# A change to a kernel

A Trainium2 kernel in raw Bass for eight cores. Each change is traced through the code before it is run; then its result is given, and at the end why.

## The inputs

From the reference program:

~~~python
kernel_name = 'mk_prb_d1_jaxref_2048_abe282'
def setup_inputs(seed: int = 0):
    np.random.seed(seed)
    _w = jnp.asarray
    def _L0_attn_setup():
        import jax, jax.numpy as jnp
        import numpy as np
        E, H, KVH, D = (2048, 16, 4, 128)
        HG, R, SYM, VAN = (12, 32, 4, 4)
        BASE = 10000
        EPS = 1e-06
        def _rms_norm(x, w):
            return x * jax.lax.rsqrt(jnp.mean(x * x, axis=-1, keepdims=True) + EPS) * w
        def _rotate_half(x):
            x1, x2 = jnp.split(x, 2, axis=-1)
            return jnp.concatenate([-x2, x1], axis=-1)
        def _rope(q, k):
            S = q.shape[2]
            inv_freq = 1.0 / BASE ** (jnp.arange(0, D, 2, dtype=jnp.float32) / D)
            t = jnp.arange(S, dtype=jnp.float32)
            freqs = jnp.outer(t, inv_freq)
            emb = jnp.concatenate([freqs, freqs], axis=-1)
            cos = jnp.cos(emb)[None, None].astype(q.dtype)
            sin = jnp.sin(emb)[None, None].astype(q.dtype)
            return (q * cos + _rotate_half(q) * sin, k * cos + _rotate_half(k) * sin)
        key = jax.random.key(seed)
        ks = jax.random.split(key, 9)
        B, S = (1, 2048)
        std = 0.02
        return {'x': jax.random.normal(ks[0], (B, S, E), jnp.float32), 'Wq': jax.random.normal(ks[1], (E, E), jnp.float32) * std, 'Wk': jax.random.normal(ks[2], (KVH * D, E), jnp.float32) * std, 'Wv': jax.random.normal(ks[3], (KVH * D, E), jnp.float32) * std, 'Wo': jax.random.normal(ks[4], (E, E), jnp.float32) * std, 'q_norm_w': jnp.ones((D,), jnp.float32), 'k_norm_w': jnp.ones((D,), jnp.float32), 'Wrq': jax.random.normal(ks[5], (HG * R, E), jnp.float32) * 0.01, 'Wrk': jax.random.normal(ks[6], (HG * R, E), jnp.float32) * 0.01, 'graph_scale': jax.random.normal(ks[7], (HG,), jnp.float32) * 0.1}
    _L0_attn_in = _L0_attn_setup()
    def _L0_ffn_setup():
        import jax, jax.numpy as jnp
        import numpy as np
        key = jax.random.key(seed)
        k1, k2, k3, k4, k5 = jax.random.split(key, 5)
        B, L, H, N = (2, 2048, 2048, 8192)
        x = jax.random.normal(k1, (B, L, H), dtype=jnp.float32)
        W0 = jax.random.normal(k2, (N, H), dtype=jnp.float32) * (1.0 / np.sqrt(H))
        bias0 = jax.random.normal(k3, (N,), dtype=jnp.float32) * 0.02
        W1 = jax.random.normal(k4, (H, N), dtype=jnp.float32) * (1.0 / np.sqrt(N))
        bias1 = jax.random.normal(k5, (H,), dtype=jnp.float32) * 0.02
        return {'x': x, 'W0': W0, 'bias0': bias0, 'W1': W1, 'bias1': bias1}
    _L0_ffn_in = _L0_ffn_setup()
    _d = {
        "L0_attn_x": _L0_attn_in["x"],
        "L0_attn_Wq": _L0_attn_in["Wq"],
        "L0_attn_Wk": _L0_attn_in["Wk"],
        "L0_attn_Wv": _L0_attn_in["Wv"],
        "L0_attn_Wo": _L0_attn_in["Wo"],
        "L0_attn_q_norm_w": _L0_attn_in["q_norm_w"],
        "L0_attn_k_norm_w": _L0_attn_in["k_norm_w"],
        "L0_attn_Wrq": _L0_attn_in["Wrq"],
        "L0_attn_Wrk": _L0_attn_in["Wrk"],
        "L0_attn_graph_scale": _L0_attn_in["graph_scale"],
        "L0_ffn_W0": _L0_ffn_in["W0"],
        "L0_ffn_bias0": _L0_ffn_in["bias0"],
        "L0_ffn_W1": _L0_ffn_in["W1"],
        "L0_ffn_bias1": _L0_ffn_in["bias1"],
    }
    _x0 = _d["L0_attn_x"]
    _d["L0_attn_x"] = jax.random.normal(jax.random.fold_in(jax.random.key(seed), 1), (8, 2048, 2048), dtype=_x0.dtype)
    del _x0
    return _d
~~~

## The kernel

This version passes the check below. Parts that the changes do not touch are left out, as marked.

~~~python
import contextlib
import numpy as np
import ml_dtypes
import concourse.bass as bass
import concourse.mybir as mybir
from concourse.bass_utils import run_bass_kernel_spmd
F32 = mybir.dt.float32
BF16 = mybir.dt.bfloat16
AF = mybir.ActivationFunctionType
ALU = mybir.AluOpType
AX = mybir.AxisListType
BFD = ml_dtypes.bfloat16
E = 2048
H = 16
KVH = 4
D = 128
HG = 12
SYM = 4
NEC = 16
WBS = 4
CBS = 8
LAG = 3
O_LAG = 17
INV_SQRT_D = float(1.0 / np.sqrt(np.float32(128.0)))
C_NEGC, C_EPSLN, C_EPSRMS, C_INV_E, C_INV_D, C_HALF, C_ZERO, C_ONE, C_NEGH, C_NEG1 = range(10)
class Use:
    def __init__(self, slot, load, released_by):
        self.slot = slot
        self.load = load
        self.released_by = released_by
def weight_plan(NN):
    load, held, done = [0] * (WBS + 3), [None] * (WBS + 3), {}
    plan = {}
    def use(key, slot):
        load[slot] += 1
        before = held[slot]
        done[key[0]] = done.get(key[0], 0) + 1
        held[slot] = (key[0], done[key[0]])
        plan[key] = Use(slot, 16 * load[slot], before)
# ... lines 40 to 55 left out
def build(S):
    NT = S // 128
    NSC = S // 512
    nc = bass.Bass("TRN2", target_bir_lowering=False)
    d_x = nc.dram_tensor("x", [S, E], F32, kind="ExternalInput").ap()
    d_xT = nc.dram_tensor("xT", [E, S], F32, kind="ExternalInput").ap()
    d_wq = nc.dram_tensor("wq", [H, 128, NEC, 128], F32, kind="ExternalInput").ap()
    d_wk = nc.dram_tensor("wk", [KVH, 128, NEC, 128], F32, kind="ExternalInput").ap()
    d_wv = nc.dram_tensor("wv", [128, 4, 4, 512], F32, kind="ExternalInput").ap()
    d_wrq = nc.dram_tensor("wrq", [3, 128, NEC, 128], F32, kind="ExternalInput").ap()
    d_wrk = nc.dram_tensor("wrk", [3, 128, NEC, 128], F32, kind="ExternalInput").ap()
    d_wo = nc.dram_tensor("wo", [16, 128, NEC, 128], F32, kind="ExternalInput").ap()
    d_w0 = nc.dram_tensor("w0", [64, 128, NEC, 128], F32, kind="ExternalInput").ap()
    d_w1 = nc.dram_tensor("w1", [16, 128, 64, 128], F32, kind="ExternalInput").ap()
    d_qnw = nc.dram_tensor("qnw", [128, 1], F32, kind="ExternalInput").ap()
    d_knw = nc.dram_tensor("knw", [128, 1], F32, kind="ExternalInput").ap()
    d_cos = nc.dram_tensor("costab", [128, S], F32, kind="ExternalInput").ap()
    d_sin = nc.dram_tensor("sintab", [128, S], F32, kind="ExternalInput").ap()
    d_rotm = nc.dram_tensor("rotm", [128, 128], BF16, kind="ExternalInput").ap()
    d_ident = nc.dram_tensor("ident", [128, 128], BF16, kind="ExternalInput").ap()
    d_mask = nc.dram_tensor("maskbuf", [128, 128], BF16, kind="ExternalInput").ap()
    d_gs = nc.dram_tensor("gs2", [128, 3], F32, kind="ExternalInput").ap()
    d_hm = nc.dram_tensor("headmask", [128, 4], F32, kind="ExternalInput").ap()
    d_b0 = nc.dram_tensor("b0r", [128, 64], F32, kind="ExternalInput").ap()
    d_b1 = nc.dram_tensor("b1r", [128, 16], F32, kind="ExternalInput").ap()
    d_cst = nc.dram_tensor("cst", [128, 10], F32, kind="ExternalInput").ap()
    d_onesm = nc.dram_tensor("onesm", [128, 128], BF16, kind="ExternalInput").ap()
    d_y1sp = nc.dram_tensor("y1sp", [E, S], BF16, kind="Internal").ap()
    d_xsp = nc.dram_tensor("xsp", [2, 128, NEC * 512], BF16, kind="Internal").ap()
    d_out = nc.dram_tensor("outT", [E, S], F32, kind="ExternalOutput").ap()
    NN = NSC * H
    KT_O = 0
    V_O = KT_O + 4 * S
    RSQ_O = V_O + NT * 512
    RSK_O = RSQ_O + 3 * S
    QT_O = RSK_O + 3 * S
    AT_O = QT_O + 4 * 512
    P_O = AT_O + 2 * 16 * 512
    WB_O = P_O + 4 * 2048
    TK_O = WB_O + WBS * 2048
    ARENA = 64 * 1024
    XS_O = V_O
    KQSQ_O = P_O
    KRAW_O = P_O + 3 * 512
    KT1_O = P_O + 6 * 512
    KT2_O = P_O + 9 * 512
    KLN_O = P_O + 10 * 512
    KRS_O = P_O + 12 * 512
    plan = weight_plan(NN)
    cx = contextlib.ExitStack()
    EC = cx.enter_context
    xnT = EC(nc.sbuf_tensor("xnT", [128, NEC * S], BF16))
    ar = EC(nc.sbuf_tensor("ar", [128, ARENA], BF16))
    xst = ar[:, XS_O:XS_O + 2 * 4096].bitcast(F32)
    tmp = EC(nc.sbuf_tensor("tmp", [128, 6 * 1024], BF16))
# ... lines 111 to 122 left out
    krs = ar[:, KRS_O:KRS_O + 2048].bitcast(F32)
    klnb = ar[:, KLN_O:KLN_O + 1024].bitcast(F32)
    cstS = EC(nc.sbuf_tensor("cstS", [128, 10], F32))
    qnwS = EC(nc.sbuf_tensor("qnwS", [128, 2], F32))
    knwS = EC(nc.sbuf_tensor("knwS", [128, 1], F32))
    hmS = EC(nc.sbuf_tensor("hmS", [128, 4], F32))
    gsS = EC(nc.sbuf_tensor("gsS", [128, 4], F32))
    b0S = EC(nc.sbuf_tensor("b0S", [128, 64], F32))
    b1S = EC(nc.sbuf_tensor("b1S", [128, 16], F32))
    lnS = EC(nc.sbuf_tensor("lnS", [128, 16], F32))
    rotmS = EC(nc.sbuf_tensor("rotmS", [128, 128], BF16))
    identS = EC(nc.sbuf_tensor("identS", [128, 128], BF16))
    onesmS = EC(nc.sbuf_tensor("onesmS", [128, 128], BF16))
    maskS = EC(nc.sbuf_tensor("maskS", [128, 128], BF16))
    statS = EC(nc.sbuf_tensor("statS", [128, 128], F32))
    scb = [EC(nc.psum_tensor("sc%d" % i, [128, 1024], F32)) for i in range(2)]
    ps = [scb[i // 2][:, i % 2 * 512:(i % 2 + 1) * 512] for i in range(4)]
    ps += [EC(nc.psum_tensor("ps%d" % i, [128, 512], F32))[:, :] for i in range(4, 8)]
    trb = [ps[i].bitcast(BF16) for i in (6, 7)]
    def sem(name):
        return EC(nc.semaphore(name))
# ... lines 144 to 162 left out
    s_gs = sem("gshalf_done")
# ... lines 164 to 173 left out
    s_rev = sem("r_evicted")
    s_vmm = sem("v_matmuls_done")
# ... lines 176 to 182 left out
    s_qt1 = sem("q_cos_product_done")
    s_rot = sem("q_rot_matmul_done")
    s_qt2 = sem("q_sin_product_done")
    s_qT = sem("q_rope_done")
    s_kT = sem("k_rope_done")
    s_z = sem("head_rows_ready")
    s_sc = sem("score_piece_done")
    s_mall = sem("row_max_ready")
    s_max = sem("negated_max_ready")
    s_d = sem("max_step_ready")
    s_exp = sem("exp_done")
    s_w = sem("piece_weights_done")
    s_scl = sem("row_scaled")
# ... lines 196 to 211 left out
    LN_SLOT = {0: 0, 2: 1, 4: 2, 6: 3}
    def xn(ec, t):
        return (t // 512) * NEC * 512 + ec * 512 + t % 512
    def slot_at(slot):
        return WB_O + slot * 2048 if slot < WBS else AT_O + (12288, 8192, 10240)[slot - WBS]
    def tab_at(i):
        return TK_O + i % 2 * 1024
    def pieces(u):
        out = []
        for r in range(2):
            L = 128 * (u // 32 * 4 + u % 2 * 2 + r + 1)
            if L <= 1024:
                out.append((r, 0, L))
            else:
                m = 512 if L <= 1280 else 1024
                out += [(r, 0, m), (r, m, L)]
        return out
    first_piece = [0]
    for u in range(2 * NN):
        first_piece.append(first_piece[-1] + len(pieces(u)))
    def row_len(u, r):
        return 128 * (u // 32 * 4 + u % 2 * 2 + r + 1)
    def p_at(u, r):
        if u < 32:
            return P_O + u % 4 * 1024 + r * 512
        if u < 64:
            return P_O + u % 4 * 2048 + r * 1024
        return u % 4 // 2 * 4096 + r * 2048 + (8192 if u % 2 else P_O)
    def p_in(u):
        return xnT if u >= 64 and u % 2 else ar
    def p_freed(u):
        if u >= 68 or 4 <= u < 32 or 36 <= u < 64:
            return u - 4
        return {32: 29, 33: 31, 64: 61, 66: 63}.get(u)
    def pt_of(v):
        w = row_len(v, 1) * 2 - 128
        if v < 32:
            o = P_O + 4096 + v % 4 * 1024
            return ar[:, o:o + w]
        o = v % 4 * 2048 if v < 64 else v % 2 * 4096
        return xnT[:, o:o + w]
    def pt_freed(v):
        if v >= 64:
            return {64: 62, 65: 64}.get(v, v - 1)
        return v - 3 if v % 32 >= 4 else 0
    def batches(v):
        return (row_len(v, 1) // 128 + 3) // 4
# ... lines 259 to 261 left out
    def by_vector(v, b):
        return v >= 64 and b == 1
    def batch_out(v, b):
        pt = pt_of(v)
        x, y = b * 1024, min(b * 1024 + 1024, row_len(v, 1) * 2 - 128)
        return pt[:, x:y], trb[1][:, 0:y - x]
    def stat(u, i, n=1, step=1):
        o = u % 4 * 32 + i
        return statS[:, o:o + n * step:step]
    def v_bank(tt):
        return ps[tt % 4] if tt < 4 else ps[6]
    def z_at(i):
        return (AT_O + 14336 if i < 16 else WB_O + 6144) + i % 4 * 512
    def z_head(i):
        return i // 16 * H + (i % 16 // 2 if i % 16 < 2 * SYM else i % 16 - SYM)
    def z_first(n):
        return n // H * 16 + (n % H * 2 if n % H < SYM else n % H + SYM)
    def o_bank(o):
        return ps[6] if o < 48 else ps[5 + o % 2]
    def wb(u, i):
        return ar[:, slot_at(u.slot) + i * 128:slot_at(u.slot) + (i + 1) * 128]
    def cring(n):
        return xnT[:, (n + 4) % CBS * 2048:((n + 4) % CBS + 1) * 2048]
    def released(u):
        stage, n = u.released_by
        if stage == "k":
            return s_kr, 30 + n
        if stage == "r":
            return s_kr, 35 + n
        if stage == "v":
            return s_vmm, 16
        return {"q": s_qmm, "o": s_omm}[stage], n
    def xn_half(t, half):
        o = t // 4 * NEC * 512 + half * 8 * 512
        return xnT[:, o:o + 8 * 512].rearrange("p (e t) -> p e t", t=512)[:, :, t % 4 * 128:t % 4 * 128 + 128]
    def ln_at(t):
        return t % 2 * 8
    def ffn_done(n):
        p, r = n // 128, n % 128
        if r < 64:
            return s_w0mm, 2 * (64 * p + r + 1)
        return s_w1blk, 64 * p + r - 63
    def sync_program(e):
        for t in range(NT):
            if t >= 2:
                e.wait_ge(s_norm, t - 1)
            e.dma_start(xst[:, t % 2 * 2048:(t % 2 + 1) * 2048],
                        d_x[t * 128:(t + 1) * 128, :]).then_inc(s_feed[t % 2], 16)
        for half in range(2):
            e.wait_ge(s_xev[half], NT)
        for c in range(2):
            e.dma_start(d_xsp[c, :, :], xnT[:, c * NEC * 512:(c + 1) * NEC * 512]).then_inc(s_xsp, 16)
        def out_tile(n):
            p, eoc, c = n // 32, n % 32 // 2, n % 2
            c += 2 * (1 - p)
            return slice(eoc * 128, (eoc + 1) * 128), slice(c * 512, (c + 1) * 512)
        def store(n):
            r, k = out_tile(n)
            e.wait_ge(s_f2, n + 1)
            e.dma_start(d_out[r, k], fst[:, 512 + n % 2 * 512:1024 + n % 2 * 512]).then_inc(s_out[n % 2], 16)
# ... lines 322 to 340 left out
    def vector_program(e):
        step = 0
        def normalise(t):
# ... lines 344 to 346 left out
            if t >= 2:
                e.wait_ge(s_norm, t - 1)
            e.reduce_sum(lnS[:, a:a + 1], xs, axis=AX.X).then_inc(s_sum, 1)
            e.wait_ge(s_sum, t + 1)
            e.wait_ge(s_sq, t + 1)
            e.tensor_scalar(lnS[:, a + 2:a + 4], lnS[:, a:a + 2], 1.0 / 2048.0, None,
                            ALU.mult).then_inc(s_mom, 1)
            e.wait_ge(s_mom, t + 1)
            e.scalar_tensor_tensor(lnS[:, a + 4:a + 5], lnS[:, a + 2:a + 3], lnS[:, a + 2:a + 3],
                                   lnS[:, a + 3:a + 4], ALU.mult, ALU.subtract).then_inc(s_var, 1)
            e.wait_ge(s_rs, t + 1)
            if t >= 2:
                e.wait_ge(s_xtr, 2 * t - 2)
            e.tensor_scalar(xnr[t % 2], xs, lnS[:, a + 2:a + 3], lnS[:, a + 6:a + 7],
                            ALU.subtract, ALU.mult).then_inc(s_norm, 1)
        def evict_xn(t):
            e.wait_ge(s_xtr, 2 * t + 2)
            e.tensor_copy(xn_half(t, 1), trb[1].rearrange("p (e t) -> p e t", t=128)).then_inc(s_xev[1], 1)
        for t in range(4):
            normalise(t)
            if t:
                evict_xn(t - 1)
        evict_xn(3)
        e.wait_ge(s_const, 160)
        e.tensor_scalar(gsS[:, 3:4], gsS[:, 0:1], 0.5, None, ALU.mult).then_inc(s_gs, 1)
        e.tensor_scalar(qnwS[:, 1:2], qnwS[:, 0:1], INV_SQRT_D, None, ALU.mult).then_inc(s_qw, 1)
        for c in range(NSC):
            for s in range(10):
                if c < NSC - 1 and s in LN_SLOT:
                    normalise(4 * (c + 1) + LN_SLOT[s])
                if c < NSC - 1 and s - 3 in LN_SLOT:
                    evict_xn(4 * (c + 1) + LN_SLOT[s - 3])
                if 2 <= s <= 5:
# ... lines 380 to 387 left out
                    e.scalar_tensor_tensor(ar[:, raw:raw + 512], ps[(10 * c + k) % 4][:, :], knwS[:, 0:1],
                                           krs[:, n % 2 * 512:(n % 2 + 1) * 512],
                                           ALU.mult, ALU.mult).then_inc(s_kraw, 1)
                    e.wait_ge(s_kraw, n + 1)
                    if k == 0:
# ... lines 393 to 395 left out
                    e.tensor_tensor(ar[:, t1:t1 + 512], ar[:, raw:raw + 512],
                                    ar[:, tab_at(c):tab_at(c) + 512], ALU.mult).then_inc(s_kt1, 1)
                if 4 <= s <= 7:
                    k = s - 4
# ... lines 400 to 404 left out
                    e.tensor_tensor(ar[:, KT2_O:KT2_O + 512], ps[5],
                                    ar[:, tab_at(c) + 512:tab_at(c) + 1024],
                                    ALU.mult).then_inc(s_kt2, 1)
                    e.wait_ge(s_kt2, n + 1)
                    e.wait_ge(s_kt1, n + 1)
# ... lines 410 to 412 left out
        def scale_q(n):
            i = 4 + n // 16
            e.wait_ge(s_qrs, n + 1)
            if n:
                e.wait_ge(s_rot, n)
                e.wait_ge(s_qt1, n)
            e.scalar_tensor_tensor(qraw, ps[6], qnwS[:, 1:2], qrs, ALU.mult, ALU.mult).then_inc(s_qraw, 1)
            e.wait_ge(s_qraw, n + 1)
            if n % 16 == 0:
                e.wait_ge(s_tab[i % 2], 32 * (i // 2 + 1))
            if n:
                e.wait_ge(s_qT, n)
            e.tensor_tensor(qt1, qraw, ar[:, tab_at(i):tab_at(i) + 512], ALU.mult).then_inc(s_qt1, 1)
        def rotate_q(n):
            i = 4 + n // 16
            qo = QT_O + n % 4 * 512
            e.wait_ge(s_rot, n + 1)
            if n:
                e.wait_ge(s_qT, n)
            e.tensor_tensor(qt2, ps[5], ar[:, tab_at(i) + 512:tab_at(i) + 1024], ALU.mult).then_inc(s_qt2, 1)
            e.wait_ge(s_qt2, n + 1)
            e.wait_ge(s_qt1, n + 1)
            e.tensor_tensor(ar[:, qo:qo + 512], qt1, qt2, ALU.add).then_inc(s_qT, 1)
        def tiny(ins):
            nonlocal step
            ins.then_inc(s_dve, 1)
            step += 1
            e.wait_ge(s_dve, step)
# ... lines 441 to 453 left out
        def scale_row(u, r):
            L, p, t = row_len(u, r), p_at(u, r), p_in(u)
            m = pieces(u)[2 * r][2] if u >= 64 else L
            if m < L:
                e.tensor_scalar(t[:, p + m:p + L], t[:, p + m:p + L], stat(u, 27 + 2 * r), None, ALU.mult)
            e.tensor_scalar(t[:, p:p + m], t[:, p:p + m], stat(u, 26 + 2 * r), None, ALU.mult).then_inc(s_scl, 1)
        def evict_p(v, b):
            e.wait_ge(s_ptr, first_batch[v] + b + 1)
            if b == 1 and pt_freed(v):
                e.wait_ge(s_av, pt_freed(v))
            to, bank = batch_out(v, b)
            e.tensor_copy(to, bank).then_inc(s_pev, 1)
        e.wait_ge(s_qw, 1)
        scale_q(0)
# ... lines 468 to 470 left out
        for u in range(2 * NN):
# ... lines 472 to 475 left out
            for k, (r, a, b) in enumerate(cut):
                e.wait_ge(s_sc, pc + 1)
                e.tensor_reduce(stat(u, 2 * r + (a > 0)), scb[pc % 2][:, 0:b - a], axis=AX.X, op=ALU.max,
                                negate=True).then_inc(s_max, 1)
# ... lines 480 to 528 left out
    def scalar_program(e):
# ... lines 530 to 539 left out
            e.activation(lnS[:, a + 5:a + 6], lnS[:, a + 4:a + 5], AF.Ln, bias=cstS[:, C_EPSLN:C_EPSLN + 1],
                         scale=cstS[:, C_NEG1:C_NEG1 + 1]).then_inc(s_lnl, 1)
            e.wait_ge(s_lnl, t + 1)
            e.activation(lnS[:, a + 6:a + 7], lnS[:, a + 5:a + 6], AF.Exp,
                         scale=cstS[:, C_NEGH:C_NEGH + 1]).then_inc(s_rs, 1)
        e.dma_start(cstS[:, :], d_cst[:, :]).then_inc(s_cst, 16)
        for dst, csrc in ((qnwS[:, 0:1], d_qnw), (knwS, d_knw), (gsS[:, 0:3], d_gs), (hmS, d_hm), (b0S, d_b0), (b1S, d_b1),
                          (rotmS, d_rotm), (identS, d_ident), (onesmS, d_onesm), (maskS, d_mask)):
            e.dma_start(dst[:, :], csrc[:, :]).then_inc(s_const, 16)
        e.wait_ge(s_cst, 16)
        def evict_xn(t):
            e.wait_ge(s_xtr, 2 * t + 1)
            e.activation(xn_half(t, 0), trb[0].rearrange("p (e t) -> p e t", t=128), AF.Copy).then_inc(s_xev[0], 1)
# ... lines 553 to 556 left out
        evict_xn(3)
        e.wait_ge(s_gs, 1)
        for c in range(NSC):
            for s in range(10):
# ... lines 561 to 580 left out
                        e.wait_ge(s_kraw, n - 1)
                    e.activation(krs[:, n % 2 * 512:(n % 2 + 1) * 512], klnb, AF.Exp,
                                 scale=cstS[:, C_NEGH:C_NEGH + 1]).then_inc(s_krs, 1)
                if s >= 4:
                    i = s - 4
                    e.wait_ge(s_kr, 10 * c + s + 1)
                    if i < 3:
                        ro = RSQ_O + i * S + c * 512
                        e.activation(ar[:, ro:ro + 512], ps[(10 * c + s) % 4][:, :], AF.Copy).then_inc(s_rev, 1)
                    else:
                        ro = RSK_O + (i - 3) * S + c * 512
                        gcol = 3 if i == 3 else i - 3
                        e.activation(ar[:, ro:ro + 512], ps[(10 * c + s) % 4][:, :], AF.Identity,
                                     scale=gsS[:, gcol:gcol + 1]).then_inc(s_rev, 1)
        def evict_v(tt):
            e.wait_ge(s_vmm, tt + 1)
            if tt == 0:
                e.wait_ge(s_norm, NT)
            e.activation(ar[:, V_O + tt * 512:V_O + (tt + 1) * 512], v_bank(tt),
                         AF.Copy).then_inc(s_vev, 1)
        def square_q(n):
            e.wait_ge(s_qmm, n + 1)
            if n:
                e.wait_ge(s_dmm, n)
            else:
                e.wait_ge(s_xtr, 2 * NT)
            e.activation(qsq, ps[6], AF.Square).then_inc(s_qsq, 1)
        def rms_q(n):
            e.wait_ge(s_dmm, n + 1)
            if n:
                e.wait_ge(s_qrs, n)
            e.activation(qln, ps[5], AF.Ln, bias=cstS[:, C_EPSRMS:C_EPSRMS + 1],
                         scale=cstS[:, C_INV_D:C_INV_D + 1]).then_inc(s_qln, 1)
            e.wait_ge(s_qln, n + 1)
            if n:
                e.wait_ge(s_qraw, n)
            e.activation(qrs, qln, AF.Exp, scale=cstS[:, C_NEGH:C_NEGH + 1]).then_inc(s_qrs, 1)
        def evict_av(v):
            sc, h, pr = v // 32, v // 2 % 16, v % 2
            e.wait_ge(s_av, v + 1)
            if sc >= 2 and v % 32 == 0:
                e.wait_ge(s_omm, 16 * (sc - 1))
            ao = AT_O + sc % 2 * 8192 + h * 512 + pr * 256
            e.activation(ar[:, ao:ao + 256], ps[4][:, 0:256], AF.Copy).then_inc(s_aT, 1)
        def evict_y1(o):
            e.wait_ge(s_omm, o + 1)
            if o >= 4:
                e.wait_ge(s_y1st[o % 4], 16 * (o // 4))
            e.activation(y1s[o % 4], o_bank(o), AF.Copy).then_inc(s_y1ev, 1)
        def wait_for_p(u):
            if p_freed(u) is not None:
                e.wait_ge(s_ptr, first_batch[p_freed(u) + 1])
            elif u in (34, 35):
                e.wait_ge(s_av, 30 + 2 * (u - 34))
            elif u == 65:
                e.wait_ge(s_xsp, 32)
                e.wait_ge(s_qmm, 32)
        def evict_p(v, b):
            e.wait_ge(s_ptr, first_batch[v] + b + 1)
            if b == 0 and pt_freed(v):
                e.wait_ge(s_av, pt_freed(v))
            if v == 32 and b == 0:
                e.wait_ge(s_xsp, 32)
                e.wait_ge(s_qmm, 16)
            to, bank = batch_out(v, b)
            e.activation(to, bank, AF.Copy).then_inc(s_pev, 1)
        def gelu(p, j, half):
            if p and j % 16 == 0 and half == 0:
                e.wait_ge(s_w1blk, 64 - 3 + j // 16)
            g = (64 * p + j) * 2 + half
            e.wait_ge(s_w0mm, g + 1)
            e.activation(ar[:, j * 1024 + half * 512:j * 1024 + (half + 1) * 512], ps[g % 4],
                         AF.Gelu, bias=b0S[:, j:j + 1]).then_inc(s_gelu, 1)
        square_q(0)
        evict_v(0)
# ... lines 656 to 694 left out
        for b in range(4):
            if not by_vector(2 * NN - 1, b):
                evict_p(2 * NN - 1, b)
            gelu(0, b // 2, b % 2)
        evict_av(2 * NN - 2)
        evict_av(2 * NN - 1)
        for o in range(48, 64):
            evict_y1(o)
        for p in range(2):
            for j in range(2 * (1 - p), 64):
                for half in range(2):
                    gelu(p, j, half)
    def tensor_program(e):
        e.wait_ge(s_const, 160)
        def bank_free(G):
            if G < 4:
                return
            c, s = (G - 4) // 10, (G - 4) % 10
            if G - 4 >= 40:
                e.wait_ge(s_vev, G - 43)
            elif s < 4:
                e.wait_ge(s_kraw, 4 * c + s + 1)
            else:
                e.wait_ge(s_rev, 6 * c + s - 3)
        def transpose_xn(t):
            e.wait_ge(s_norm, t + 1)
            for half in range(2):
                if t:
                    e.wait_ge(s_xev[half], t)
                for i in range(8):
                    ec = half * 8 + i
                    mm = e.transpose(trb[half][:, i * 128:(i + 1) * 128], xnr[t % 2][:, ec * 128:(ec + 1) * 128],
                                     identS[:, :])
                mm.then_inc(s_xtr, 1)
        for t in range(4):
            transpose_xn(t)
        for c in range(NSC):
            for half in range(2):
                e.wait_ge(s_xev[half], 4 * (c + 1))
            for s in range(10):
                G = 10 * c + s
# ... lines 736 to 741 left out
                for ec in range(NEC):
                    mm = e.matmul(ps[G % 4][:, :], ar[:, wo + ec * 128:wo + (ec + 1) * 128],
                                  xnT[:, xn(ec, c * 512):xn(ec, c * 512) + 512],
                                  start=(ec == 0), stop=(ec == NEC - 1))
                mm.then_inc(s_kr, 1)
                if 2 <= s <= 5:
                    n = 4 * c + s - 2
# ... lines 749 to 764 left out
        def value(tt):
# ... lines 766 to 769 left out
            if tt == 0:
                for i in range(4):
                    e.wait_ge(s_wload[i], plan[("v", i)].load)
            for ec in range(NEC):
                vo = WB_O + ec // 4 * 2048 + ec % 4 * 512
                mm = e.matmul(v_bank(tt), xnT[:, xn(ec, tt * 128):xn(ec, tt * 128) + 128],
                              ar[:, vo:vo + 512], start=(ec == 0), stop=(ec == NEC - 1))
            mm.then_inc(s_vmm, 1)
        def query(n, lo=0, hi=NEC):
            u, sc = plan[("q", n)], n // 16
            if lo == 0:
                e.wait_ge(s_wload[u.slot], u.load)
                if n:
                    e.wait_ge(s_qraw, n)
# ... lines 784 to 790 left out
            if hi == NEC:
                mm.then_inc(s_qmm, 1)
        def sum_q(n):
            e.wait_ge(s_qsq, n + 1)
            if n:
                e.wait_ge(s_qt2, n)
            else:
                e.wait_ge(s_kt2, 16)
            e.matmul(ps[5], onesmS[:, :], qsq, start=True, stop=True).then_inc(s_dmm, 1)
        def rot_q(n):
            e.wait_ge(s_qraw, n + 1)
            e.wait_ge(s_qln, n + 1)
            e.matmul(ps[5], rotmS[:, :], qraw, start=True, stop=True).then_inc(s_rot, 1)
        def output(o, lo=0, hi=NEC):
            u, sc = plan[("o", o)], o // 16
            if lo == 0:
                e.wait_ge(s_wload[u.slot], u.load)
                if o >= 48:
                    e.wait_ge(s_y1ev, o - 1)
                elif o:
                    e.wait_ge(s_y1ev, o)
                e.wait_ge(s_qraw, min(o + O_LAG + 3, NN))
                e.wait_ge(s_aT, 32 * (sc + 1))
            for ec in range(lo, hi):
                ao = AT_O + sc % 2 * 8192 + ec * 512
                mm = e.matmul(o_bank(o), wb(u, ec), ar[:, ao:ao + 512], start=(ec == 0), stop=(ec == NEC - 1))
            if hi == NEC:
                mm.then_inc(s_omm, 1)
        def scores(u, r, a, b, pc):
            n, sc, h = u // 2, u // 32, u // 2 % 16
            g, c = h // 4, h // 4
            last = b == row_len(u, r)
            so = (u % 2 * 2 + r) * 128
            qo = QT_O + n % 4 * 512 + so
            if pc >= 2:
                e.wait_ge(s_exp, pc - 1)
            if h < HG and a == 0 and r == 0 and u % 2 == 0:
                e.wait_ge(s_z, z_first(n + 1))
            for x in range(a, b, 512):
                y = min(x + 512, b)
                bank = scb[pc % 2][:, x - a:y - a]
                diag = last and y == b
                mm = e.matmul(bank, ar[:, qo:qo + 128], ar[:, KT_O + g * S + x:KT_O + g * S + y],
                              start=True, stop=(h >= HG and not diag))
                if diag:
                    mm = e.matmul(scb[pc % 2][:, y - a - 128:y - a], identS[:, :], maskS[:, :],
                                  start=False, stop=(h >= HG))
                if h < HG:
                    z = z_at(z_first(n)) + so
                    mm = e.matmul(bank, ar[:, z:z + 128], ar[:, RSK_O + c * S + x:RSK_O + c * S + y],
                                  start=False, stop=(h >= SYM))
                if h < SYM:
                    z = z_at(z_first(n) + 1) + so
                    mm = e.matmul(bank, ar[:, z:z + 128], ar[:, RSQ_O + c * S + x:RSQ_O + c * S + y],
                                  start=False, stop=True)
            mm.then_inc(s_sc, 1)
        def attend(v, part, parts):
            g, nt = v // 2 % 16 // 4, row_len(v, 1) // 128
            lo, hi = nt * part // parts, nt * (part + 1) // parts
            if part == 0:
                e.wait_ge(s_pev, first_batch[v + 1])
                if v:
                    e.wait_ge(s_aT, v)
            for tt in range(lo, hi):
                x = 0 if tt < nt - 1 else 128
                mm = e.matmul(ps[4][:, x:256], ar[:, V_O + tt * 512 + g * 128:V_O + tt * 512 + (g + 1) * 128],
                              pt_of(v)[:, tt * 256:(tt + 1) * 256 - x], start=(tt == 0), stop=(tt == nt - 1))
            if part == parts - 1:
                mm.then_inc(s_av, 1)
        def transpose_p(v, b):
            nt, B = row_len(v, 1) // 128, first_batch[v] + b
# ... lines 862 to 866 left out
            for tt in range(4 * b, min(4 * b + 4, nt)):
                for r in range(2):
                    if r == 1 or tt < nt - 1:
                        p = p_at(v, r) + tt * 128
                        mm = e.transpose(trb[1][:, o:o + 128], p_in(v)[:, p:p + 128], identS[:, :])
                        o += 128
            mm.then_inc(s_ptr, 1)
        def expand(p, j, halves=(0, 1)):
            w = 128 * p + j
            e.wait_ge(s_cload[w % CBS], 16 * (w // CBS + 1))
            for half in halves:
                g = (64 * p + j) * 2 + half
                if g >= 4:
                    e.wait_ge(s_gelu, g - 3)
                for ec in range(NEC):
                    mm = e.matmul(ps[g % 4], cring(w)[:, ec * 128:(ec + 1) * 128],
                                  xnT[:, xn(ec, (2 + half) * 512):xn(ec, (2 + half) * 512) + 512],
                                  start=(ec == 0), stop=(ec == NEC - 1))
                mm.then_inc(s_w0mm, 1)
        query(0)
        value(0)
# ... lines 888 to 895 left out
        e.wait_ge(s_kT, 16)
        e.wait_ge(s_rev, 24)
        pc = 0
        for u in range(2 * NN):
# ... lines 900 to 928 left out
        e.wait_ge(s_exp, pc)
        for b in range(4):
            transpose_p(2 * NN - 1, b)
            expand(0, b // 2, (b % 2,))
        attend(2 * NN - 2, 0, 1)
        attend(2 * NN - 1, 0, 1)
        for o in range(48, 64):
            output(o)
        for p in range(2):
            if p:
                e.wait_ge(s_xre, 32)
            for j in range(2 * (1 - p), 64):
                expand(p, j)
            if p == 0:
                e.wait_ge(s_y1ev, 64)
            for eoc in range(16):
                n = 32 * p + 2 * eoc
                for q in range(4):
                    w = 128 * p + 64 + eoc * 4 + q
                    e.wait_ge(s_cload[w % CBS], 16 * (w // CBS + 1))
                    if eoc == 0:
                        e.wait_ge(s_gelu, 128 * p + 32 * (q + 1))
                    if q == 0 and n >= 4:
                        e.wait_ge(s_f1, n - 2)
                    for half in range(2):
# ... lines 954 to 958 left out
                        if q == 3 and half == 0:
                            mm.then_inc(s_w1mm, 1)
                    mm.then_inc(s_w1blk, 1)
    def gpsimd_program(e):
        uses = list(plan)
        def load(k):
            if k >= len(uses):
                return
            key = uses[k]
            u = plan[key]
            if key[0] == "v":
                src = d_wv[:, key[1], :, :]
            elif key[0] == "k":
                src = d_wk[key[1], :, :, :]
            else:
                src = {"q": d_wq, "o": d_wo}[key[0]][key[1] % 16, :, :, :]
            if u.released_by:
                free, value = released(u)
                e.wait_ge(free, value)
            e.dma_start(ar[:, slot_at(u.slot):slot_at(u.slot) + 2048], src).then_inc(s_wload[u.slot], 16)
        def ffn_load(n):
            r = n % 128
            src = d_w0[r, :, :, :] if r < 64 else d_w1[(r - 64) // 4, :, r % 4 * 16:(r % 4 + 1) * 16, :]
            if n >= CBS:
                free, value = ffn_done(n - CBS)
                e.wait_ge(free, value)
            e.dma_start(cring(n), src).then_inc(s_cload[n % CBS], 16)
        def tables(i):
            c, to = i % 4, tab_at(i)
            for src in (d_cos, d_sin):
                e.dma_start(ar[:, to:to + 512], src[:, c * 512:(c + 1) * 512]).then_inc(s_tab[i % 2], 16)
                to += 512
        def store_y1(o):
            e.wait_ge(s_y1ev, o + 1)
            e.dma_start(d_y1sp[o % 16 * 128:(o % 16 + 1) * 128, o // 16 * 512:(o // 16 + 1) * 512],
                        y1s[o % 4]).then_inc(s_y1st[o % 4], 16)
        def x_here(t):
            e.wait_ge(s_feed[t % 2], 16 * (t // 2 + 1))
# ... lines 997 to 1001 left out
        for i in range(6):
            x_here((3, 4, 4, 5, 5, 6)[i])
            src = d_wrq[i, :, :, :] if i < 3 else d_wrk[i - 3, :, :, :]
            e.dma_start(ar[:, AT_O + i * 2048:AT_O + (i + 1) * 2048], src).then_inc(s_rload[i], 16)
        tables(1)
        load(8)
        for i in range(2, 5):
            e.wait_ge(s_kT, 4 * (i - 1))
            tables(i)
        for k in range(4, 8):
            load(k)
        load(9)
        load(10)
        e.wait_ge(s_kT, 16)
        tables(5)
        def head_rows(n):
            c, j, i = n % H // 4, n % H % 4, z_first(n)
            for x, ro in enumerate((RSQ_O, RSK_O) if n % H < SYM else (RSQ_O,)):
                if i + x >= 4:
                    e.wait_ge(s_sc, first_piece[2 * z_head(i + x - 4) + 2])
                if i + x == 16:
                    e.wait_ge(s_vmm, NT)
                o = ro + c * S + n // H * 512
                z = z_at(i + x)
                e.tensor_scalar(ar[:, z:z + 512], ar[:, o:o + 512], hmS[:, j:j + 1], None,
                                ALU.mult).then_inc(s_z, 1)
        e.wait_ge(s_rev, 24)
        head_rows(0)
        load(11)
        k = 12
        for n in range(NN):
            if n + 1 < NN and (n + 1) % H < HG:
                head_rows(n + 1)
            if n in (18, 34):
                e.wait_ge(s_qT, n - 2)
                tables(6 + n // 34)
            if n < 12:
                load(k)
                k += 1
            if n == 12:
                for i in range(3):
                    load(k)
                    k += 1
            if H <= n + 2 < NN:
                load(k)
                k += 1
            if n >= O_LAG:
                load(k)
                k += 1
            if n > O_LAG:
                store_y1(n - O_LAG - 1)
        for n in range(CBS):
            if n in (0, 2):
                e.wait_ge(s_ptr, first_batch[126 + n])
            if n in (4, 6):
                e.wait_ge(s_av, 127 + (n - 4) // 2)
            ffn_load(n)
            if n == 1:
                load(k)
                k += 1
                store_y1(46)
        store_y1(47)
        for o in range(48, 64):
            load(k)
            k += 1
            store_y1(o)
        for n in range(CBS, 256):
            ffn_load(n)
    with cx:
        block = EC(nc.Block())
        block.sync(sync_program)
        block.vector(vector_program)
        block.scalar(scalar_program)
# ... lines 1075 to 1077 left out
def _colblocks(WT, nb):
    K, N = WT.shape
    assert N == nb * 128
    return np.ascontiguousarray(WT.reshape(K // 128, 128, nb, 128).transpose(2, 1, 0, 3))
def _host_inputs(S, L0_attn_Wq, L0_attn_Wk, L0_attn_Wv, L0_attn_Wo,
                 L0_attn_q_norm_w, L0_attn_k_norm_w, L0_attn_Wrq, L0_attn_Wrk,
                 L0_attn_graph_scale, L0_ffn_W0, L0_ffn_bias0, L0_ffn_W1,
                 L0_ffn_bias1):
    f32 = np.float32
    base = {}
    base["wq"] = _colblocks(np.ascontiguousarray(L0_attn_Wq.T), 16)
    base["wk"] = _colblocks(np.ascontiguousarray(L0_attn_Wk.T), 4)
    base["wv"] = np.ascontiguousarray(
        np.ascontiguousarray(L0_attn_Wv.T).reshape(4, 4, 128, 512).transpose(2, 0, 1, 3))
    base["wrq"] = _colblocks(np.ascontiguousarray(L0_attn_Wrq.T), 3)
    base["wrk"] = _colblocks(np.ascontiguousarray(L0_attn_Wrk.T), 3)
    base["wo"] = _colblocks(np.ascontiguousarray(L0_attn_Wo.T), 16)
    base["w0"] = _colblocks(np.ascontiguousarray(L0_ffn_W0.T), 64)
    base["w1"] = _colblocks(np.ascontiguousarray(L0_ffn_W1.T), 16)
    qw = np.asarray(L0_attn_q_norm_w, f32)
    kw = np.asarray(L0_attn_k_norm_w, f32)
    base["qnw"] = np.ascontiguousarray(qw.reshape(128, 1))
    base["knw"] = np.ascontiguousarray(kw.reshape(128, 1))
    expnt = np.arange(0, 128, 2, dtype=f32) / f32(128.0)
    invf = (f32(1.0) / np.power(f32(10000.0), expnt)).astype(f32)
    t = np.arange(S, dtype=f32)
    freqs = np.outer(t, invf).astype(f32)
    emb = np.concatenate([freqs, freqs], axis=1)
    base["costab"] = np.ascontiguousarray(np.cos(emb).T.astype(f32))
    base["sintab"] = np.ascontiguousarray(np.sin(emb).T.astype(f32))
    rotm = np.zeros((128, 128), np.float32)
    for d in range(64):
        rotm[d + 64, d] = -1.0
        rotm[d, d + 64] = 1.0
    base["rotm"] = rotm.astype(BFD)
    base["ident"] = np.eye(128, dtype=BFD)
    mp = np.arange(128)[:, None]
    mm_ = np.arange(128)[None, :]
    base["maskbuf"] = np.where(mm_ <= mp, 0.0, -1e30).astype(BFD)
    gs = np.asarray(L0_attn_graph_scale, f32)
    gs2 = np.zeros((128, 3), f32)
    for c in range(3):
        gs2[:, c] = gs[4 * c + np.arange(128) // 32]
    base["gs2"] = gs2
    base["headmask"] = (np.arange(128)[:, None] // 32 == np.arange(4)[None, :]).astype(f32)
    base["b0r"] = np.ascontiguousarray(np.asarray(L0_ffn_bias0, f32).reshape(64, 128).T)
    base["b1r"] = np.ascontiguousarray(np.asarray(L0_ffn_bias1, f32).reshape(16, 128).T)
    cst = np.zeros((128, 10), f32)
    cst[:, 1] = 1e-5
    cst[:, 2] = 1e-6
# ... lines 1128 to 1137 left out
def kernel(L0_attn_x, L0_attn_Wq, L0_attn_Wk, L0_attn_Wv, L0_attn_Wo,
           L0_attn_q_norm_w, L0_attn_k_norm_w, L0_attn_Wrq, L0_attn_Wrk,
           L0_attn_graph_scale, L0_ffn_W0, L0_ffn_bias0, L0_ffn_W1, L0_ffn_bias1):
    S = L0_attn_x.shape[1]
    base = _host_inputs(S, L0_attn_Wq, L0_attn_Wk, L0_attn_Wv, L0_attn_Wo,
                        L0_attn_q_norm_w, L0_attn_k_norm_w, L0_attn_Wrq,
                        L0_attn_Wrk, L0_attn_graph_scale, L0_ffn_W0,
                        L0_ffn_bias0, L0_ffn_W1, L0_ffn_bias1)
    nc = build(S)
    B = L0_attn_x.shape[0]
# ... lines 1148 to 1158 left out
~~~

## The check

Each version is built for the chip and then run in the instruction-level simulator with its race detector on. The run must end, and the outputs must be finite and agree with the reference within bounds. A version can fail by a data race, a semaphore race, a deadlock, NaN or inf, wrong values, a read of memory that it has not written, or a refusal by the build. The simulator fills memory that was never written with NaN and refuses most reads of bytes that still belong to an earlier tile.

## Change 1, to the kernel above

~~~diff
--- before.py
+++ after.py
@@ -74,7 +74,7 @@
     d_rotm = nc.dram_tensor("rotm", [128, 128], BF16, kind="ExternalInput").ap()
     d_ident = nc.dram_tensor("ident", [128, 128], BF16, kind="ExternalInput").ap()
     d_mask = nc.dram_tensor("maskbuf", [128, 128], BF16, kind="ExternalInput").ap()
-    d_gs = nc.dram_tensor("gs2", [128, 3], F32, kind="ExternalInput").ap()
+    d_gs = nc.dram_tensor("gs2", [128, 4], F32, kind="ExternalInput").ap()
     d_hm = nc.dram_tensor("headmask", [128, 4], F32, kind="ExternalInput").ap()
     d_b0 = nc.dram_tensor("b0r", [128, 64], F32, kind="ExternalInput").ap()
     d_b1 = nc.dram_tensor("b1r", [128, 16], F32, kind="ExternalInput").ap()
@@ -126,7 +126,7 @@
     qnwS = EC(nc.sbuf_tensor("qnwS", [128, 2], F32))
     knwS = EC(nc.sbuf_tensor("knwS", [128, 1], F32))
     hmS = EC(nc.sbuf_tensor("hmS", [128, 4], F32))
-    gsS = EC(nc.sbuf_tensor("gsS", [128, 4], F32))
+    gsS = EC(nc.sbuf_tensor("gsS", [128, 6], F32))
     b0S = EC(nc.sbuf_tensor("b0S", [128, 64], F32))
     b1S = EC(nc.sbuf_tensor("b1S", [128, 16], F32))
     lnS = EC(nc.sbuf_tensor("lnS", [128, 16], F32))
@@ -186,6 +186,8 @@
     s_qT = sem("q_rope_done")
     s_kT = sem("k_rope_done")
     s_z = sem("head_rows_ready")
+    s_zm = sem("pair_rows_cleared")
+    s_zd = sem("pair_rows_copied")
     s_sc = sem("score_piece_done")
     s_mall = sem("row_max_ready")
     s_max = sem("negated_max_ready")
@@ -270,12 +272,18 @@
         return statS[:, o:o + n * step:step]
     def v_bank(tt):
         return ps[tt % 4] if tt < 4 else ps[6]
-    def z_at(i):
-        return (AT_O + 14336 if i < 16 else WB_O + 6144) + i % 4 * 512
-    def z_head(i):
-        return i // 16 * H + (i % 16 // 2 if i % 16 < 2 * SYM else i % 16 - SYM)
-    def z_first(n):
-        return n // H * 16 + (n % H * 2 if n % H < SYM else n % H + SYM)
+    def z_at(n):
+        h = n % H
+        return (AT_O + 14336 if n < H else WB_O + 6144) + (h % 2 + (0 if h < SYM else 2)) * 512
+    def z_before(n):
+        h = n % H
+        if h % HG >= 2 and h not in (4, 5):
+            return n - 2
+        return n - H + (2 if h < SYM else 6) if n >= 2 * H else None
+    def rk_at(h):
+        if h < SYM:
+            return RSQ_O if h < 2 else RSK_O
+        return RSK_O + h // 4 * S
     def o_bank(o):
         return ps[6] if o < 48 else ps[5 + o % 2]
     def wb(u, i):
@@ -311,6 +319,17 @@
             e.wait_ge(s_xev[half], NT)
         for c in range(2):
             e.dma_start(d_xsp[c, :, :], xnT[:, c * NEC * 512:(c + 1) * NEC * 512]).then_inc(s_xsp, 16)
+        e.wait_ge(s_rev, 24)
+        for n in range(NN):
+            h = n % H
+            if h < SYM:
+                e.wait_ge(s_zm, 2 if n < H else 4)
+                if z_before(n) is not None:
+                    e.wait_ge(s_sc, first_piece[2 * z_before(n) + 2])
+                a, o = h % 2 * 64, rk_at(h) + n // H * 512
+                for to, at in ((a, a + 32), (a + 32, a)):
+                    e.dma_start(ar[to:to + 32, z_at(n):z_at(n) + 512],
+                                ar[at:at + 32, o:o + 512]).then_inc(s_zd, 16)
         def out_tile(n):
             p, eoc, c = n // 32, n % 32 // 2, n % 2
             c += 2 * (1 - p)
@@ -368,7 +387,7 @@
                 evict_xn(t - 1)
         evict_xn(3)
         e.wait_ge(s_const, 160)
-        e.tensor_scalar(gsS[:, 3:4], gsS[:, 0:1], 0.5, None, ALU.mult).then_inc(s_gs, 1)
+        e.tensor_scalar(gsS[:, 4:6], gsS[:, 0:4:3], 0.5, None, ALU.mult).then_inc(s_gs, 1)
         e.tensor_scalar(qnwS[:, 1:2], qnwS[:, 0:1], INV_SQRT_D, None, ALU.mult).then_inc(s_qw, 1)
         for c in range(NSC):
             for s in range(10):
@@ -543,7 +562,7 @@
             e.activation(lnS[:, a + 6:a + 7], lnS[:, a + 5:a + 6], AF.Exp,
                          scale=cstS[:, C_NEGH:C_NEGH + 1]).then_inc(s_rs, 1)
         e.dma_start(cstS[:, :], d_cst[:, :]).then_inc(s_cst, 16)
-        for dst, csrc in ((qnwS[:, 0:1], d_qnw), (knwS, d_knw), (gsS[:, 0:3], d_gs), (hmS, d_hm), (b0S, d_b0), (b1S, d_b1),
+        for dst, csrc in ((qnwS[:, 0:1], d_qnw), (knwS, d_knw), (gsS[:, 0:4], d_gs), (hmS, d_hm), (b0S, d_b0), (b1S, d_b1),
                           (rotmS, d_rotm), (identS, d_ident), (onesmS, d_onesm), (maskS, d_mask)):
             e.dma_start(dst[:, :], csrc[:, :]).then_inc(s_const, 16)
         e.wait_ge(s_cst, 16)
@@ -584,12 +603,11 @@
                 if s >= 4:
                     i = s - 4
                     e.wait_ge(s_kr, 10 * c + s + 1)
-                    if i < 3:
-                        ro = RSQ_O + i * S + c * 512
+                    ro = (RSQ_O if i < 3 else RSK_O) + i % 3 * S + c * 512
+                    if i in (1, 2):
                         e.activation(ar[:, ro:ro + 512], ps[(10 * c + s) % 4][:, :], AF.Copy).then_inc(s_rev, 1)
                     else:
-                        ro = RSK_O + (i - 3) * S + c * 512
-                        gcol = 3 if i == 3 else i - 3
+                        gcol = {0: 4, 3: 5}.get(i, i - 3)
                         e.activation(ar[:, ro:ro + 512], ps[(10 * c + s) % 4][:, :], AF.Identity,
                                      scale=gsS[:, gcol:gcol + 1]).then_inc(s_rev, 1)
         def evict_v(tt):
@@ -698,10 +716,15 @@
             gelu(0, b // 2, b % 2)
         evict_av(2 * NN - 2)
         evict_av(2 * NN - 1)
+        j = 2
         for o in range(48, 64):
             evict_y1(o)
+            for _ in range(1 + o % 2):
+                for half in range(2):
+                    gelu(0, j, half)
+                j += 1
         for p in range(2):
-            for j in range(2 * (1 - p), 64):
+            for j in range(26 * (1 - p), 64):
                 for half in range(2):
                     gelu(p, j, half)
     def tensor_program(e):
@@ -818,14 +841,17 @@
                 mm.then_inc(s_omm, 1)
         def scores(u, r, a, b, pc):
             n, sc, h = u // 2, u // 32, u // 2 % 16
-            g, c = h // 4, h // 4
+            g = h // 4
             last = b == row_len(u, r)
             so = (u % 2 * 2 + r) * 128
             qo = QT_O + n % 4 * 512 + so
             if pc >= 2:
                 e.wait_ge(s_exp, pc - 1)
             if h < HG and a == 0 and r == 0 and u % 2 == 0:
-                e.wait_ge(s_z, z_first(n + 1))
+                if h < SYM:
+                    e.wait_ge(s_zd, 32 * (sc * SYM + h + 1))
+                else:
+                    e.wait_ge(s_z, sc * (HG - SYM) + h - SYM + 1)
             for x in range(a, b, 512):
                 y = min(x + 512, b)
                 bank = scb[pc % 2][:, x - a:y - a]
@@ -836,12 +862,8 @@
                     mm = e.matmul(scb[pc % 2][:, y - a - 128:y - a], identS[:, :], maskS[:, :],
                                   start=False, stop=(h >= HG))
                 if h < HG:
-                    z = z_at(z_first(n)) + so
-                    mm = e.matmul(bank, ar[:, z:z + 128], ar[:, RSK_O + c * S + x:RSK_O + c * S + y],
-                                  start=False, stop=(h >= SYM))
-                if h < SYM:
-                    z = z_at(z_first(n) + 1) + so
-                    mm = e.matmul(bank, ar[:, z:z + 128], ar[:, RSQ_O + c * S + x:RSQ_O + c * S + y],
+                    z = z_at(n) + so
+                    mm = e.matmul(bank, ar[:, z:z + 128], ar[:, rk_at(h) + x:rk_at(h) + y],
                                   start=False, stop=True)
             mm.then_inc(s_sc, 1)
         def attend(v, part, parts):
@@ -932,12 +954,16 @@
             expand(0, b // 2, (b % 2,))
         attend(2 * NN - 2, 0, 1)
         attend(2 * NN - 1, 0, 1)
+        j = 2
         for o in range(48, 64):
             output(o)
+            for _ in range(1 + o % 2):
+                expand(0, j)
+                j += 1
         for p in range(2):
             if p:
                 e.wait_ge(s_xre, 32)
-            for j in range(2 * (1 - p), 64):
+            for j in range(26 * (1 - p), 64):
                 expand(p, j)
             if p == 0:
                 e.wait_ge(s_y1ev, 64)
@@ -1014,23 +1040,26 @@
         load(10)
         e.wait_ge(s_kT, 16)
         tables(5)
+        def clear_pairs(n):
+            for j in range(2):
+                rows = slice(64 * (1 - j), 64 * (1 - j) + 64)
+                e.memset(ar[rows, z_at(n + j):z_at(n + j) + 512], 0.0).then_inc(s_zm, 1)
         def head_rows(n):
-            c, j, i = n % H // 4, n % H % 4, z_first(n)
-            for x, ro in enumerate((RSQ_O, RSK_O) if n % H < SYM else (RSQ_O,)):
-                if i + x >= 4:
-                    e.wait_ge(s_sc, first_piece[2 * z_head(i + x - 4) + 2])
-                if i + x == 16:
-                    e.wait_ge(s_vmm, NT)
-                o = ro + c * S + n // H * 512
-                z = z_at(i + x)
-                e.tensor_scalar(ar[:, z:z + 512], ar[:, o:o + 512], hmS[:, j:j + 1], None,
-                                ALU.mult).then_inc(s_z, 1)
+            h = n % H
+            if z_before(n) is not None:
+                e.wait_ge(s_sc, first_piece[2 * z_before(n) + 2])
+            o = RSQ_O + h // 4 * S + n // H * 512
+            e.tensor_scalar(ar[:, z_at(n):z_at(n) + 512], ar[:, o:o + 512], hmS[:, h % 4:h % 4 + 1], None,
+                            ALU.mult).then_inc(s_z, 1)
+        clear_pairs(0)
+        load(11)
         e.wait_ge(s_rev, 24)
-        head_rows(0)
-        load(11)
         k = 12
         for n in range(NN):
-            if n + 1 < NN and (n + 1) % H < HG:
+            if n == 13:
+                e.wait_ge(s_vmm, NT)
+                clear_pairs(H)
+            if SYM <= (n + 1) % H < HG:
                 head_rows(n + 1)
             if n in (18, 34):
                 e.wait_ge(s_qT, n - 2)
@@ -1050,6 +1079,9 @@
                 k += 1
             if n > O_LAG:
                 store_y1(n - O_LAG - 1)
+        for i in range(2):
+            load(k)
+            k += 1
         for n in range(CBS):
             if n in (0, 2):
                 e.wait_ge(s_ptr, first_batch[126 + n])
@@ -1057,15 +1089,21 @@
                 e.wait_ge(s_av, 127 + (n - 4) // 2)
             ffn_load(n)
             if n == 1:
+                store_y1(46)
                 load(k)
                 k += 1
-                store_y1(46)
-        store_y1(47)
+        ffn, used = CBS, 2
         for o in range(48, 64):
-            load(k)
-            k += 1
-            store_y1(o)
-        for n in range(CBS, 256):
+            if o + 2 < 64:
+                load(k)
+                k += 1
+            while ffn < CBS + used:
+                ffn_load(ffn)
+                ffn += 1
+            store_y1(o - 1)
+            used += 1 + o % 2
+        store_y1(63)
+        for n in range(ffn, 256):
             ffn_load(n)
     with cx:
         block = EC(nc.Block())
@@ -1089,8 +1127,12 @@
     base["wk"] = _colblocks(np.ascontiguousarray(L0_attn_Wk.T), 4)
     base["wv"] = np.ascontiguousarray(
         np.ascontiguousarray(L0_attn_Wv.T).reshape(4, 4, 128, 512).transpose(2, 0, 1, 3))
-    base["wrq"] = _colblocks(np.ascontiguousarray(L0_attn_Wrq.T), 3)
-    base["wrk"] = _colblocks(np.ascontiguousarray(L0_attn_Wrk.T), 3)
+    wrq, wrk = np.array(L0_attn_Wrq.T), np.array(L0_attn_Wrk.T)
+    pairs = np.stack([wrk[:, :128].reshape(E, SYM, 32), wrq[:, :128].reshape(E, SYM, 32)], axis=2)
+    wrq[:, :128] = pairs[:, :2].reshape(E, 128)
+    wrk[:, :128] = pairs[:, 2:].reshape(E, 128)
+    base["wrq"] = _colblocks(wrq, 3)
+    base["wrk"] = _colblocks(wrk, 3)
     base["wo"] = _colblocks(np.ascontiguousarray(L0_attn_Wo.T), 16)
     base["w0"] = _colblocks(np.ascontiguousarray(L0_ffn_W0.T), 64)
     base["w1"] = _colblocks(np.ascontiguousarray(L0_ffn_W1.T), 16)
@@ -1115,9 +1157,13 @@
     mm_ = np.arange(128)[None, :]
     base["maskbuf"] = np.where(mm_ <= mp, 0.0, -1e30).astype(BFD)
     gs = np.asarray(L0_attn_graph_scale, f32)
-    gs2 = np.zeros((128, 3), f32)
-    for c in range(3):
+    gs2 = np.zeros((128, 4), f32)
+    for c in (1, 2):
         gs2[:, c] = gs[4 * c + np.arange(128) // 32]
+    pair = np.arange(128) // 64
+    rk = np.arange(128) // 32 % 2 == 0
+    gs2[:, 0] = np.where(rk, gs[pair], 2.0)
+    gs2[:, 3] = np.where(rk, gs[2 + pair], 2.0)
     base["gs2"] = gs2
     base["headmask"] = (np.arange(128)[:, None] // 32 == np.arange(4)[None, :]).astype(f32)
     base["b0r"] = np.ascontiguousarray(np.asarray(L0_ffn_bias0, f32).reshape(64, 128).T)
~~~

### Trace

1. Hunks in order:
   - `gs2` grows to [128, 4] and `gsS` to [128, 6].
   - Semaphores `s_zm` and `s_zd` are new.
   - `z_at`/`z_before`/`rk_at` replace `z_first`/`z_head`.
   - sync gains a loop of two SBUF-to-SBUF DMAs per symmetric head, on `s_zd`.
   - vector halves `gsS` columns 0 and 3 into 4 and 5.
   - scalar loads four columns and picks scales 4 and 5 for evictions i=0 and i=3.
   - scalar and tensor interleave FFN steps j=2.. with outputs 48..63.
   - `scores` waits on `s_zd` or `s_z` and does one graph matmul.
   - gpsimd adds `clear_pairs`, moves the `s_vmm` wait to n=13 and reorders weight and ring loads.
   - The host interleaves Wrk/Wrq columns and builds the new scales.

2. Is the scale slice legal and written? `gsS[:, 0:4:3]` names columns 0 and 3, two elements, and the output `4:6` is two. The DMA fills `gsS[:, 0:4]`, and `e.wait_ge(s_const, 160)` precedes the read. Scalar waits `s_gs` 1 before using columns 4 and 5. Closed.

3. Does the algebra hold? `pairs` is [E, 4, 2, 32] with rk first, so RSQ chunk 0 holds rk0, rq0, rk1, rq1, and RSK chunk 0 holds heads 2 and 3 likewise. Column 0 is gs on rk rows and 2.0 on rq rows; halved, it is gs/2 and 1. The DMAs swap the 32-row halves, so the product is rq_i·rk_j·gs/2 + rk_i·rq_j·gs/2, the sum that the old two matmuls formed. `a = h % 2 * 64` and `rk_at` agree for h=0..3. The other 64 rows must be zero: j=0 clears rows 64..127 of the even slot and j=1 clears rows 0..63 of the odd one. They stay zero, since the DMAs write only a..a+63. Values agree.

4. Are z slots reused safely? Slots 0 and 1 serve h<4; slots 2 and 3 serve h=4..11. `z_before(2)`=0 and `z_before(6)`=4. For n=32 it is 18, and for n=36 it is 26, the last users of those slots. n=16, 17, 20 and 21 use the WB_O+6144 region for the first time; `e.wait_ge(s_vmm, NT)` at n=13 precedes `clear_pairs(H)`, sync waits `s_zm` 4, and heads 20 and 21 come later on Pool. The first region starts at AT_O+14336, past the last extra weight slot at AT_O+12288..14336. Within this arithmetic, the line `e.wait_ge(s_sc, first_piece[2 * z_before(n) + 2])` closes the overwrite question.

5. Does the operand form suit its engine? DMA partition starts are 0, 32, 64 and 96 with 32 rows of 512 bf16, no cast, on sync. The memsets are on SBUF by Pool with 64 rows. Both are plain forms. The source rows were evicted before `e.wait_ge(s_rev, 24)`.

6. Which increments can meet the waits on `s_zd`? The sync trips:
   - n=0: `s_zm` >= 2, `z_before(0)` is None, two DMAs issued, +32 in all.
   - n=1: the same `s_zm` wait, already met; h=1, `z_before(1)` is None; two more DMAs, +32 in all.
   - n=2: waits for head 0's scores.

   Nothing on sync waits for head 0's copies between n=0 and n=1, so four DMAs of 16 are in flight on one semaphore.

   Tensor at u=0 has `e.wait_ge(s_zd, 32 * (sc * SYM + h + 1))`, which is 32. The total available without any action by tensor is 64. The Trainium skill's DMA page says a DMA's engines finish independently, that completion is not FIFO per issuing engine, and that with two DMAs in flight on one semaphore the wait can pass before the earlier has landed. So 32 may be formed with part of head 1's increments while head 0's rows are still missing.

7. Could another wait order them? Head 0's `scores` has only this wait for its z rows; `s_rev` and `s_kT` cover the sources and keys. Being on one sync queue does not close it, by the same page. Two DMAs within one head would be fine, since both are demanded; the fault comes from the two heads. The pattern recurs: once head 0's scores end, sync issues n=2 while tensor may still need 64 for head 1, so head 1's wait can be met partly by head 2's increments. In chunk 1, n=16 and n=17 both have `z_before` None and can go out together even earlier. The kernel's other DMA streams use one semaphore per slot (`s_feed[t % 2]`, `s_tab[i % 2]`, `s_wload[u.slot]`), or wait for a whole total (`s_xsp`, 32).

8. Does the FFN interleave stay consistent? The sum of 1 + o%2 over 48..63 is 24, so j runs 2..25 and the rest starts at 26, the same on both engines. Outputs use ps[5] and ps[6], expands ps[0..3]. Gelu writes up to 26·1024 = 26624, below AT_O = 30720, so `AT` stays readable for outputs. V, K and RS data are dead after `evict_av(2 * NN - 1)`. At p=0 the later `s_y1ev` 64 wait stays.

9. Can the Pool reordering block? Loads after the loop number 2+1+14 = 17, covering o=47..63 as before. At o=48, ring loads 8 and 9 need expands 0 and 1; at o=49, load 10 needs expand 2, which follows output 48. `evict_y1(o)` needs store o−4, and store o−1 is issued on trip o. No cycle shows. The exact release slots in `weight_plan` are left out, and so is where `value` is called relative to n=13; neither gives a visible cycle.

10. Weighing: the algebra, slots and FFN interleave hold. The certain fault is the shared `s_zd`: at the first head the wait for 32 can be met by increments of two heads' unordered DMAs, on the program's own structure. A data race on the z rows follows from it, but the ambiguous wait is met first. The forecast is a semaphore race at `s_zd`.

Verdict before the run: it fails with a semaphore race (chance of passing: 7 in 100).

### Result

The version failed with a semaphore race.

~~~text
SemaphoreRace: PE (I-9639) waits for semaphore $167 pair_rows_copied >= 32, which can be met by SP (I-82) (incremented it to 16), SP (I-83) (incremented it to 32) and also by SP (I-85) (incremented it to 48), SP (I-86) (incremented it to 64): on hardware the wait may pass after either.
~~~

## Trying a fix

Step 6 found this: PE's I-9639 is head 0's wait for `pair_rows_copied` 32; I-82 and I-83 are its copies, I-85 and I-86 (48, 64) head 1's. Repair: one count per z slot, `s_zd[h % 2]`, also curing step 7's recurrences without serialising the copies.

~~~diff
--- before.py
+++ after.py
@@ -188,5 +188,5 @@
     s_z = sem("head_rows_ready")
     s_zm = sem("pair_rows_cleared")
-    s_zd = sem("pair_rows_copied")
+    s_zd = [sem("pair_rows_copied%d" % i) for i in range(2)]
     s_sc = sem("score_piece_done")
     s_mall = sem("row_max_ready")
@@ -330,5 +330,5 @@
                 for to, at in ((a, a + 32), (a + 32, a)):
                     e.dma_start(ar[to:to + 32, z_at(n):z_at(n) + 512],
-                                ar[at:at + 32, o:o + 512]).then_inc(s_zd, 16)
+                                ar[at:at + 32, o:o + 512]).then_inc(s_zd[h % 2], 16)
         def out_tile(n):
             p, eoc, c = n // 32, n % 32 // 2, n % 2
@@ -850,5 +850,5 @@
             if h < HG and a == 0 and r == 0 and u % 2 == 0:
                 if h < SYM:
-                    e.wait_ge(s_zd, 32 * (sc * SYM + h + 1))
+                    e.wait_ge(s_zd[h % 2], 32 * (sc * SYM // 2 + h // 2 + 1))
                 else:
                     e.wait_ge(s_z, sc * (HG - SYM) + h - SYM + 1)
~~~

Each semaphore gains 32 per head, and heads 2, 18, 32, 34, 48 and 50 wait for scores of the same-parity predecessor. Head 16 has no such wait, but `s_zm` 4 follows `head_rows(11)`, hence head 9's scores; heads of odd parity match. The waits run 32, 64, up to 256. One more semaphore is allocated. The main risk is a fault hidden in the FFN interleave or in the Pool loads whose plan is left out. Chance of passing: 85 in 100.

The patched version deadlocked.

~~~text
DeadlockException: Deadlock detected!
simulate(): machine quiescent with 5 timeline(s) still parked — deadlock:
  Core 0: PE waits for PL, PL waits for PE.
  Core 0: PE is stuck at I-18189 (EventSemaphore, just before kernel.py:904): ffn_slot0_loaded (Sem119) is 0 and must be >= 16. PL I-27753 (DMACopy, kernel.py:1011) would add 16, but comes 3 instructions after I-27750, where PL is stuck; 31 more instructions would add to it.
  Core 0: PL is stuck at I-27750 (EventSemaphore, just before kernel.py:1004): o_matmuls_done (Sem180) is 48 and must be >= 49. PE I-18336 (Matmult, kernel.py:839) would add 1, but comes 147 instructions after I-18189, where PE is stuck; 15 more instructions would add to it.
[cut]
~~~

### A second try, on top of the first

The semaphore race is gone; it hid a deadlock. PL's I-27750 lies three instructions before ring load 0's DMA, I-27753, so it is the wait of the second `load(k)` ahead of the ring. Counting 136 uses and 122 loads by the end of the head loop leaves 14, likely `o` 50 to 63, not step 9's 17. The second is then `o` 51, which likely reuses output 48's slot: `o_matmuls_done` 49. PE, at 48, needs `ffn_slot0_loaded` for `expand(0, 0)` before output 48. The new `for i in range(2):` set this off; the call at `n == 1` and the trips' calls also run two further ahead than the count allows. Only one load may precede the ring, none fall within it, and trip `o` should load `o + 3`. The message is cut after PL.

~~~diff
--- before.py
+++ after.py
@@ -1080,7 +1080,6 @@
             if n > O_LAG:
                 store_y1(n - O_LAG - 1)
-        for i in range(2):
-            load(k)
-            k += 1
+        load(k)
+        k += 1
         for n in range(CBS):
             if n in (0, 2):
@@ -1091,9 +1090,7 @@
             if n == 1:
                 store_y1(46)
-                load(k)
-                k += 1
         ffn, used = CBS, 2
         for o in range(48, 64):
-            if o + 2 < 64:
+            if o + 3 < 64:
                 load(k)
                 k += 1
~~~

The first load already passed its wait, so the ring follows. Trip `o` then waits at most for output `o`, which needs ring slots loaded on earlier trips and `y1` stores up to `o - 6`; `evict_y1(o)` needs store `o - 4`. One load plus trips 48 to 60 give 14. The slot rotation rests on left-out lines, and a race in the untested FFN interleave could still show. Chance of passing: 83 in 100.

The patched version passed the check.

The run confirms that both faults are gone; the patched version was not run on a chip. It cures them, and the pair copies and the FFN interleave stay. It gives up prefetch distance: one load before the ring instead of two. "none fall within it" is false: output 48, likely awaited at `n == 1`, needs only ring slots 0 and 1. The try is also wrong that the trips' calls run too far ahead. If a slot is freed three outputs back, trip `o` of the change waits for output `o + 2`, and the ring loads and `y1` stores which that output needs are issued before trip `o`, so these calls close no cycle. Moving them was not tested alone. The count of `k` to 122 is on printed lines; the 136 uses, their order and the rotation rest on left-out lines of `weight_plan`, though the message's wait for 49 fits them.

## Why change 1 failed

The first rule comes from the DMA page of the Trainium skill: a DMA's engines finish independently, so with two DMAs in flight on one semaphore a wait can pass before the earlier one has landed. Before the change the z rows were written by Pool compute instructions, counted on `s_z` in the order in which Pool issued them.

A chip can be harmed: the page reports stale reads on trn2 from such sharing, and tensor could read unfinished z rows; this kernel was not run on one.

The second rule is about program order: an engine blocked in a wait issues nothing behind it, so a load whose slot is freed by later work must not stand ahead of a load that this work needs. Before the change all eight ring loads but those after `n == 1` preceded even the first of the last weight loads, and those for the later outputs came after the whole ring.

The trace in hindsight. The forecast was right about the first failure, and step 6 decided it. Step 7 rightly refused queue order as protection.

Step 9 was wrong. It took the loads after the head loop as 17 for outputs 47 to 63 and saw no cycle; the second run deadlocked in exactly this Pool order. It had noted that the releases in `weight_plan` are left out, but counted calls rather than remaining uses: `load` returns at once when `k >= len(uses)`, so a surplus call leaves no mark. The semaphore race stopped the first run and hid this.

The data race on the z rows named in step 10 was not reported; in the patched version the waits per parity close it. Step 8 held: the FFN interleave is unchanged in the patched version, which passed.

To carry over. When compute writes are replaced by DMAs that count on one semaphore, check for each intermediate wait whether the next item's DMAs can be issued before that wait passes; issue order on one queue does not make the count mean the earlier DMAs landed. When loads are moved forward on a queue, find which use each call really loads, and check that its wait needs nothing that is issued behind it.
